# A change to a kernel

A Trainium2 kernel in raw Bass. Each change is traced through the code before it is run; then its result is given, and at the end why.

## The inputs

From the reference program:

~~~python
kernel_name = 'mk_perceiver_d1_seqx_r2_d7e19f'
~~~

The reference program's inputs, by name, type and shape:

~~~text
x: float32 [64, 32, 2048]
ctx_4096: float32 [64, 257, 2048]
L0_attn_Wq: float32 [2048, 64, 32]
L0_attn_bq: float32 [64, 32]
L0_attn_Wk: float32 [2048, 64, 1]
L0_attn_bk: float32 [64, 1]
L0_attn_Wv: float32 [2048, 64, 1]
L0_attn_bv: float32 [64, 1]
L0_ffn_weight_q3: int32 [131072, 32]
L0_ffn_weight_ranges: float16 [131072, 2]
L0_ffn_bias: float16 [2048]
~~~

## The kernel

This version passes the check below. Parts that the changes do not touch are left out, as marked.

~~~python
# ... lines 1 to 10 stand in the diff
P = 128
EPS = 1e-5
LO = 2048.0
def wait(eng, sem, value):
    if isinstance(value, int) and value <= 0:
# ... lines 16 to 19 left out
def at(eng, value):
    return value if isinstance(value, int) else eng.snap(value)
def late(i, turns):
    return not isinstance(i, int) or i >= turns
# ... lines 24 to 30 left out
def build(nc, x, ctx_kv, Wq, bq, Wk, bk, Wv, bv, q3, ranges, bias, out):
    B, Q, D = x.shape
    K = ctx_kv.shape[1]
    DH, H = Wq.shape[1], Wq.shape[2]
    NB = P // Q
    NT = B // NB
    DC = D // P
    KC = K // P
    DB = D // 512
    CPB = 512 // P
    NW = 3 * DH
    GROUP = q3.shape[1]
    G = D // GROUP
    assert K == KC * P + 1 and D == DH * H and NT % 2 == 0
    x_tok = x.rearrange("b q d -> (b q) d")
    out_tok = out.rearrange("b q d -> (b q) d")
    x2_dram = nc.dram_tensor("x2_scratch", (B * Q, D), F32).ap()
    with ExitStack() as ctx:
        def sb(name, shape, dt):
            return ctx.enter_context(nc.sbuf_tensor(name, shape, dt))
        def sem(name):
            return ctx.enter_context(nc.semaphore(name))
# ... lines 53 to 61 stand in the diff
    link(nc.gpsimd.tensor_tensor(v, stats[:, 1:2], eps, ALU.add))
    link(nc.gpsimd.tensor_tensor(y, v, minus_half, ALU.pow))
    link(nc.gpsimd.tensor_tensor(a, y, y, ALU.mult))
    link(nc.gpsimd.tensor_tensor(a, a, v, ALU.mult))
    link(nc.gpsimd.tensor_tensor(a, a, minus_half, ALU.mult))
    link(nc.gpsimd.tensor_tensor(a, a, three_halves, ALU.add))
    link(nc.gpsimd.tensor_tensor(r, y, a, ALU.mult))
    link(nc.gpsimd.tensor_tensor(a, stats[:, 0:1], r, ALU.mult))
    return nc.gpsimd.tensor_tensor(nb, a, minus_one, ALU.mult)
# ... lines 71 to 87 stand in the diff
            return ctx.enter_context(nc.sbuf_tensor(name, shape, dt))
        def psum(name, shape):
# ... lines 90 to 112 stand in the diff
        mv2 = sb("mv2", [P, 2])
        nf1 = sb("nf1", [P, 5])
        nf2 = sb("nf2", [P, 5])
        s_last = sb("s_last", [P, 2])
# ... lines 117 to 127 stand in the diff
        qkv_sums = psum("qkv_sums", [P, 512])
        x_loaded = [sem(f"x_loaded{n}") for n in range(2)]
        last_loaded = [sem(f"last_loaded{n}") for n in range(2)]
        keys_loaded = [sem(f"keys_loaded{n}") for n in range(DB + 1)]
        w_loaded = [sem(f"w_loaded{n}") for n in range(WRING)]
# ... lines 133 to 153 left out
        residual_ready = sem("residual_ready")
# ... lines 155 to 162 left out
        x2_stored = [sem(f"x2_stored{n}") for n in range(2)]
# ... lines 164 to 199 left out
        def _(sp):
            def load_x(i, p, freed=0):
                row0 = at(sp, i * P)
                wait(sp, residual_ready, freed)
                sp.dma_start(xa[:, p, :], x_tok[bass.ds(row0, P), :]).then_inc(x_loaded[p], 16)
            def load_last(i, p):
                batch = [at(sp, i * NB + b) for b in range(NB)]
                wait(sp, residual_ready, i - 1)
# ... lines 208 to 217 left out
            def load_first(i, p):
                batch = [at(sp, i * NB + b) for b in range(NB)]
                wait(sp, pv_filled, i * DB - DB)
                pass_by(sp, sp_passed)
                load_block(i, p, 0, batch)
            def load_others(i, p):
                batch = [at(sp, i * NB + b) for b in range(NB)]
                for n, d in enumerate(PV_ORDER[:-1]):
                    wait(sp, pv_filled, i * DB + (n + 1 - DB))
                    pass_by(sp, sp_passed)
                    load_block(i, p, d, batch)
            def store_x2(m, p):
                row0 = at(sp, m * P)
                wait(sp, x2_ready, m + 1)
                sp.dma_start(x2_dram[bass.ds(row0, P), :], xb[:, p, :]).then_inc(x2_stored[p], 16)
# ... lines 233 to 239 left out
            def tile(i, p):
                if late(i, 2):
                    store_x2(i - 2, p)
                if not isinstance(i, int) or i + 1 < NT:
                    load_others(i + 1, 1 - p)
                if not isinstance(i, int) or i + 2 < NT:
                    load_x(i + 2, p, freed=i + 1)
# ... lines 247 to 256 stand in the diff
                wait(pe, bank_emptied[s], n - 1)
                for j, block_in in enumerate(blocks):
                    mm = nc.tensor.transpose(bank[s][:, j * P:(j + 1) * P], block_in, ident[:])
                mm.then_inc(bank_full[s], 1)
# ... lines 261 to 263 left out
            def turn_chunk(i, p, c):
                block_slot = slot(c // CPB, p)
                if c % CPB == 0:
                    pe.wait_ge(keys_loaded[block_slot], keys_landed(i, p, c // CPB))
                for h in range(2):
                    turn(pair_use(i, c // 2), 2 * (c % 2) + h,
                         [keys[:, block_slot, 2 * h + b, kc, (c % CPB) * P:(c % CPB + 1) * P]
                          for b in range(2) for kc in range(KC)])
            def score_chunk(i, c):
# ... lines 273 to 278 left out
                for b in range(NB):
                    mm = nc.tensor.matmul(scores[b * Q:(b + 1) * Q, 0:K0], xn1T[:, c, b * Q:(b + 1) * Q],
                                          keysT[:, c % 4, b, :], start=(c == 0), stop=(c == DC - 1))
                mm.then_inc(chunk_scored, 1)
            def project(i):
# ... lines 284 to 286 left out
                for c in range(DC):
                    mm = nc.tensor.matmul(qkv_sums[:, 0:NW], xn2T[:, c, :], wqkv[:, c, :],
                                          start=(c == 0), stop=(c == DC - 1))
                mm.then_inc(qkv_done, 1)
# ... lines 291 to 297 left out
            def tile(i, p):
# ... lines 299 to 307 left out
                if isinstance(i, int) and i == 1:
                    pe.wait_ge(w_summed, DC)
# ... lines 310 to 314 left out
                for kc in range(KC):
                    mm = nc.tensor.transpose(scores[:, kc * P:(kc + 1) * P], probs[:, kc * P:(kc + 1) * P],
                                             ident[:])
                mm.then_inc(probsT_done, 1)
                pe.wait_ge(probsT_read, i + 1)
                for n, d in enumerate(PV_ORDER):
                    wait(pe, pv_emptied, i * DB + (n - 1))
                    for kc in range(KC):
                        for b in range(NB):
                            mm = nc.tensor.matmul(pvb[n % 2][b * Q:(b + 1) * Q, :],
# ... lines 325 to 327 left out
                    mm.then_inc(pv_filled, 1)
            pe.wait_ge(consts_ready, CONSTS_READY)
            turn_ahead(0, 0)
            tiles(pe, tile)
            pe.wait_ge(xn2_ready, NT)
# ... lines 333 to 335 left out
        def _(act):
# ... lines 337 to 342 left out
            def exp_slice(m, s):
                act.wait_ge(prod_ready, m * NS + (s + 1))
                nc.scalar.activation(prod[:, s], prod[:, s], ACT.Exp, scale=SCALE).then_inc(exp_ready, 1)
            def empty_chunk(i, c):
                wait(act, chunk_scored, i * DC + (c - 3))
# ... lines 348 to 350 left out
            def tile(i, p):
                for c in range(DC):
# ... lines 353 to 356 left out
                    if c in EXP_AFTER and late(i, 2):
                        exp_slice(i - 2, EXP_AFTER.index(c))
                act.wait_ge(negmax_ready, i + 1)
                wait(act, probsT_done, i)
                nc.scalar.activation(probs[:], scores[:, 0:K0], ACT.Exp, bias=row[:, 1:2],
                                     accum_out=row[:, 2:3]).then_inc(probs_ready, 1)
                nc.scalar.activation(row[:, 3:4], s_last[:, p:p + 1], ACT.Exp, bias=row[:, 1:2]).then_inc(probs_ready, 1)
                if not isinstance(i, int) or i + 1 < NT:
                    empty_tokens(xn1_use(i + 1), xn1T)
                act.wait_ge(probsT_done, i + 1)
                nc.scalar.copy(probsT[:].rearrange("p c n -> p (c n)"), scores[:, 0:K0]).then_inc(probsT_read, 1)
                if not isinstance(i, int) or i + 1 < NT:
                    empty_chunk(i + 1, 0)
                    empty_chunk(i + 1, 1)
            empty_tokens(xn1_use(0), xn1T)
# ... lines 372 to 381 stand in the diff
                dve.wait_ge(x_loaded[p], landed(i, p))
                wait(dve, factors1_ready, i)
                for d in range(DB):
                    nc.vector.bn_stats(bn1[:, d], xa[:, p, d * 512:(d + 1) * 512]).then_inc(bn1_step, 1)
                dve.wait_ge(bn1_step, (i + 1) * DB)
                pass_by(dve, dve_passed)
                nc.vector.bn_aggr(mv1[:], bn1[:].rearrange("p d s -> p (d s)")).then_inc(stats1_ready, 1)
            def normalise(i, factors_ready, xn_ready, target, source, factors):
                dve.wait_ge(factors_ready, i + 1)
                nc.vector.tensor_scalar(target, source, factors[:, 3:4], factors[:, 4:5], ALU.mult,
                                        ALU.add).then_inc(xn_ready, 1)
            def qkv_out(i, p):
                q, k = qkv[:, p, 0:DH], qkv[:, p, DH:2 * DH]
                dve.wait_ge(qkv_done, i)
                nc.vector.tensor_tensor(qkv[:, p], qkv_sums[:, 0:NW], bias_qkv[:], ALU.add).then_inc(qkv_read, 1)
                dve.wait_ge(qkv_read, i)
                nc.vector.tensor_reduce(kext[:, 0:1], k, AX.X, ALU.max).then_inc(ext_step, 1)
                nc.vector.tensor_reduce(kext[:, 1:2], k, AX.X, ALU.min).then_inc(ext_step, 1)
                dve.wait_ge(ext_step, i * 2)
                nc.vector.tensor_scalar(qlow[:], q, kext[:, 1:2], None, ALU.mult).then_inc(top_step, 1)
                dve.wait_ge(top_step, i)
                nc.vector.scalar_tensor_tensor(top[:, p], q, kext[:, 0:1], qlow[:],
                                               ALU.mult, ALU.max).then_inc(top_ready, 1)
            def sum_probs(m, s):
                dve.wait_ge(exp_ready, m * NS + (s + 1))
                nc.vector.tensor_reduce(den[:, s * DS:(s + 1) * DS], prod[:, s], AX.X,
                                        ALU.add).then_inc(den_ready, 1)
            def sum_weighted(m, s):
                dve.wait_ge(weighted_ready, m * NS + (s + 1))
                nc.vector.tensor_reduce(num[:, s * DS:(s + 1) * DS], prod[:, s], AX.X,
                                        ALU.add).then_inc(num_ready, 1)
            def finish_self(m):
                dve.wait_ge(den_ready, m * NS + NS)
                nc.vector.reciprocal(rden[:], den[:]).then_inc(rden_step, 1)
                dve.wait_ge(rden_step, m + 1)
                dve.wait_ge(num_ready, m * NS + NS)
                nc.vector.tensor_tensor(o[:], num[:], rden[:], ALU.mult).then_inc(o_ready, 1)
            def sum_heads(c):
                dve.wait_ge(w_loaded[c % WRING], 16 * (c // WRING + 1))
                nc.vector.tensor_reduce(wqkv[:, c, 0:DH],
                                        wstage[c % WRING].rearrange("p (d h) -> p d h", h=H),
                                        AX.X, ALU.add).then_inc(w_summed, 1)
            def score_last(i, p):
                dve.wait_ge(last_loaded[p], i * (8 * NB) + (16 - 8 * p) * NB)
# ... lines 426 to 429 left out
            def tile(i, p):
# ... lines 431 to 458 left out
                dve.wait_ge(chunk_scored, (i + 1) * DC)
# ... lines 460 to 462 left out
                nc.vector.tensor_scalar(row[:, 1:2], row[:, 0:1], s_last[:, p:p + 1], -1.0, ALU.max,
                                        ALU.mult).then_inc(negmax_ready, 1)
                dve.wait_ge(probs_ready, (i + 1) * 2)
                link(nc.vector.tensor_tensor(row[:, 4:5], row[:, 2:3], row[:, 3:4], ALU.add))
                link(nc.vector.reciprocal(row[:, 5:6], row[:, 4:5]))
                link(nc.vector.tensor_tensor(row[:, 6:7], row[:, 3:4], row[:, 5:6], ALU.mult))
                if late(i, 2):
                    dve.wait_ge(x2_stored[p], landed(i - 2, p))
                nc.vector.scalar_tensor_tensor(xb[:, p, :], last[:, p, :], row[:, 6:7], xa[:, p, :], ALU.mult,
                                               ALU.add).then_inc(residual_ready, 1)
                if isinstance(i, int) and i == 1:
                    qkv_out(i, 0)
                dve.wait_ge(residual_ready, i + 1)
                wait(dve, factors2_ready, i)
                for n, d in enumerate(PV_ORDER):
                    part = xb[:, p, d * 512:(d + 1) * 512]
                    dve.wait_ge(pv_filled, i * DB + (n + 1))
                    nc.vector.scalar_tensor_tensor(part, pvb[n % 2][:], row[:, 5:6], part, ALU.mult,
                                                   ALU.add).then_inc(pv_emptied, 1)
                    dve.wait_ge(pv_emptied, i * DB + (n + 1))
                    nc.vector.bn_stats(bn2[:, d], part).then_inc(bn2_step, 1)
# ... lines 484 to 489 stand in the diff
                    score_last(1, 1)
                dve.wait_ge(last_scored, i + 2 if more else NT)
                normalise(i, factors2_ready, xn2_ready, xn[:], xb[:, p, :], nf2)
            stats1(0, 0)
            normalise(0, factors1_ready, xn1_ready, xn[:], xa[:, 0, :], nf1)
            score_last(0, 0)
            dve.wait_ge(small_loaded, 48)
            nc.vector.tensor_reduce(bias_qkv[:, 0:DH], xb[:, 0, :].rearrange("p (d h) -> p d h", h=H), AX.X,
# ... lines 498 to 511 stand in the diff
                link = chain(pool, step, i * NORM_LINKS)
                pool.wait_ge(stats_ready, i + 1)
                wait(pool, xn_ready, i)
                norm_factors(nc, pool, link, mv, nf, consts).then_inc(factors_ready, 1)
            def product(m, p, s):
                n = m * NS + (s + 1)
                S = prod[:, s]
                nc.gpsimd.tensor_tensor(S, qkv[:, p, s * DS:(s + 1) * DS].unsqueeze(2).broadcast_to((P, DS, DH)),
                                        qkv[:, p, DH:2 * DH].unsqueeze(1).broadcast_to((P, DS, DH)),
                                        ALU.mult).then_inc(outer_step, 1)
                pool.wait_ge(outer_step, n)
                nc.gpsimd.tensor_tensor(S, S, top[:, p, s * DS:(s + 1) * DS].unsqueeze(2)
                                        .broadcast_to((P, DS, DH)), ALU.subtract).then_inc(prod_ready, 1)
            def weigh(m, p, s):
                pool.wait_ge(den_ready, m * NS + (s + 1))
                S = prod[:, s]
                nc.gpsimd.tensor_tensor(S, S, qkv[:, p, 2 * DH:3 * DH].unsqueeze(1).broadcast_to((P, DS, DH)),
                                        ALU.mult).then_inc(weighted_ready, 1)
            def products(m, p, slices):
                pool.wait_ge(top_ready, m + 1)
                for s in slices:
                    product(m, p, s)
            def add_self(m, p):
                pool.wait_ge(o_ready, m + 1)
                rows = xb[:, p, :].rearrange("p (d h) -> p d h", h=H)
                nc.gpsimd.tensor_tensor(rows, rows,
                                        o[:].unsqueeze(2).broadcast_to((P, DH, H)),
                                        ALU.add).then_inc(x2_ready, 1)
# ... lines 540 to 547 left out
            nc.gpsimd.memset(ident[:], 0.0).then_inc(consts_ready, 1)
            for n, value in enumerate(NORM_CONSTS):
                nc.gpsimd.memset(consts[:, n:n + 1], value).then_inc(consts_ready, 1)
            pool.wait_ge(consts_ready, CONSTS_READY - 1)
            nc.gpsimd.affine_select(out=ident[:], in_=ident[:], compare_op=ALU.not_equal, fill=1.0, base=0,
                                    pattern=[[-1, P]], channel_multiplier=1).then_inc(consts_ready, 1)
# ... lines 554 to 559 left out
            def load_w(c):
                wait(pool, w_summed, c - WRING + 1)
                pool.dma_start(wstage[c % WRING], Wq[c * P:(c + 1) * P].rearrange("p d h -> p (d h)")
                               ).then_inc(w_loaded[c % WRING], 16)
            factors(0, norm1_step, mv1, nf1, stats1_ready, factors1_ready, xn1_ready)
            factors(1, norm1_step, mv1, nf1, stats1_ready, factors1_ready, xn1_ready)
            pool.dma_start(wqkv[:, :, DH:2 * DH], Wk.rearrange("(c p) d o -> p c (d o)", p=P)
                           ).then_inc(wkv_loaded, 16)
            pool.dma_start(wqkv[:, :, 2 * DH:3 * DH], Wv.rearrange("(c p) d o -> p c (d o)", p=P)
# ... lines 569 to 573 left out
            for c in range(WRING, DC):
                load_w(c)
            products(0, 0, (0, 1))
            factors(1, norm2_step, mv2, nf2, stats2_ready, factors2_ready, xn2_ready)
            products(0, 0, (2, 3))
            with pool.Fori(1, NT // 2 - 1) as j:
                tile(j * 2, 0)
# ... lines 581 to 609 stand in the diff
        bn3 = sb("bn3", [P, DB, 6])
        mv3 = sb("mv3", [P, 2])
# ... lines 612 to 626 stand in the diff
        small_ready = sem("small_ready")
        bn3_step = sem("bn3_step")
        dve_passed3 = sem("dve_passed3")
        stats3_ready = sem("stats3_ready")
        norm3_step = sem("norm3_step")
# ... lines 632 to 637 stand in the diff
        def tiles(eng, tile):
            with eng.Fori(1, NT // 2 - 1) as j:
                tile(j * 2, 0)
                tile(j * 2 + 1, 1)
            tile(NT - 2, 0)
            tile(NT - 1, 1)
        def more(i):
            return not isinstance(i, int) or i + 1 < NT
        def landed(i, p):
            return i * 8 + (16 - 8 * p)
        def rows_use(t):
            return t + 1 if t < TPB else t + 3
        def token_use(i):
            return TPB + 1 + i if isinstance(i, int) and i < 2 else i + (OT + 1)
# ... lines 652 to 658 stand in the diff
                    sp.wait_ge(*freed)
                sp.dma_start(x2[:, p, :], x2_dram[bass.ds(row0, P), :]).then_inc(x2_loaded[p], 16)
            def store(i, p, count):
                row0 = at(sp, i * P)
# ... lines 663 to 682 stand in the diff
                store(i - 1, 1 - p, i * DB)
                if more(i):
                    load_x2(i + 1, 1 - p, freed=(out_stored[1 - p], landed(i - 1, 1 - p)))
            tiles(sp, tile)
            store(NT - 1, 1, NT * DB)
            for p in range(2):
                sp.wait_ge(out_stored[p], 16 * (NT // 2))
        @block.tensor
        def _(pe):
            def turn(n, s, blocks):
                wait(pe, turned_emptied[s], n - 1)
                for j, block_in in enumerate(blocks):
                    mm = nc.tensor.transpose(bank[s][:, j * P:(j + 1) * P], block_in, ident[:])
                mm.then_inc(turned_full[s], 1)
            def turn_tokens(i):
                pe.wait_ge(xn3_ready, i + 1)
# ... lines 699 to 716 stand in the diff
                turn_rows(t)
            turn_tokens(0)
            turn_tokens(1)
            for d in range(DB):
                for u in range(4):
                    pe.wait_ge(turned_emptied[u], rows_use(TPB * (d + 1) - 1))
                for p in range(2):
                    pe.wait_ge(small_ready, p + 1)
                    product(p, d, (2 * d + p) % DB, 2 * d + p)
                    if d + 1 < DB:
                        turn_rows(TPB * (d + 1) + 2 * p)
                        turn_rows(TPB * (d + 1) + 2 * p + 1)
            turn_tokens(2)
            def tile(i, p):
                pe.wait_ge(small_ready, i + 1)
                for d in range(DB):
                    if d == 2 and more(i):
                        turn_tokens(i + 1)
                    product(p, d, d, i * DB + d)
            tiles(pe, tile)
        @block.scalar
        def _(act):
            def token_high(i, p):
                for u in range(4):
                    act.wait_ge(turned_full[u], token_use(i))
# ... lines 742 to 750 stand in the diff
                rows_high(t)
            token_high(0, 0)
# ... lines 753 to 758 stand in the diff
                    token_high(i + 1, 1 - p)
            tiles(act, tile)
        @block.vector
        def _(dve):
            def stats(i, p):
                dve.wait_ge(x2_loaded[p], landed(i, p))
                wait(dve, factors3_ready, i)
                for d in range(DB):
                    nc.vector.bn_stats(bn3[:, d], x2[:, p, d * 512:(d + 1) * 512]).then_inc(bn3_step, 1)
                dve.wait_ge(bn3_step, (i + 1) * DB)
                pass_by(dve, dve_passed3)
                nc.vector.bn_aggr(mv3[:], bn3[:].rearrange("p d s -> p (d s)")).then_inc(stats3_ready, 1)
            def normalise(i, p):
                dve.wait_ge(factors3_ready, i + 1)
                if late(i, 1):
                    dve.wait_ge(turned_full[3], token_use(i - 1) if isinstance(i, int) else i + OT)
                nc.vector.tensor_scalar(xn3[:], x2[:, p, :], nf3[:, 3:4], nf3[:, 4:5], ALU.mult,
                                        ALU.add).then_inc(xn3_ready, 1)
            def token_low(i, p):
                for u in range(4):
                    dve.wait_ge(high_ready, 4 * (token_use(i) - 1) + u + 1 if isinstance(i, int)
                                else i * 4 + (4 * OT + u + 1))
                    part = slice(4 * u, 4 * u + 4)
                    nc.vector.tensor_tensor(x_low[:, p, part, :].rearrange("p c n -> p (c n)"), bank[u][:],
                                            x_high[:, p, part, :].rearrange("p c n -> p (c n)"),
# ... lines 784 to 815 stand in the diff
                    if t == 0:
                        normalise(0, 0)
# ... lines 818 to 820 left out
            for d in range(DB):
                for p in range(2):
# ... lines 823 to 830 stand in the diff
            stats(2, 0)
            normalise(2, 0)
            token_low(2, 0)
            def tile(i, p):
# ... lines 835 to 838 left out
                for d in range(DB):
                    if d == 2 and more(i):
                        token_low(i + 1, 1 - p)
                    add_residual(p, d, d, i * DB + (d + 1))
            tiles(dve, tile)
        @block.gpsimd
        def _(pool):
            def factors(i):
                link = chain(pool, norm3_step, i * NORM_LINKS)
                pool.wait_ge(stats3_ready, i + 1)
                wait(pool, xn3_ready, i)
                norm_factors(nc, pool, link, mv3, nf3, consts).then_inc(factors3_ready, 1)
# ... lines 851 to 874 stand in the diff
                if more(i):
                    factors(i + 1)
                    add_bias(i + 1, 1 - p)
# ... lines 878 to 880 left out
def kernel(**inputs):
    import numpy as np
    import concourse.bacc as bacc
    from concourse.bass_utils import run_bass_kernel_spmd
# ... lines 885 to 894 left out
~~~

## The check

Each version is built for the chip and then run in the instruction-level simulator with its race detector on. The run must end, and the outputs must be finite and agree with the reference within bounds. A version can fail by a data race, a semaphore race, a deadlock, NaN or inf, wrong values, a read of memory that it has not written, or a refusal by the build. The simulator fills memory that was never written with NaN and refuses most reads of bytes that still belong to an earlier tile. The race detector takes semaphore waits and drains, with what follows from them, as order. Queue order serves between TensorE's matmuls and transposes, except in the row-tile case below; on another engine it does not order a compute instruction's write after an earlier compute instruction's read, whatever the distance. It also counts as data races, when nothing orders them, two engines on one PSUM bank and 32-partition quadrant, reads included; two matmuls from different row tiles of one tiling mode into one bank and quadrant; and two Pool instructions in which different Q7 cores both read or both write the same 16 partitions, the cores being counted from each operand's start partition. A wait on an engine's compute instruction covers its earlier compute instructions. Most reads of SBUF or PSUM bytes last written under another tensor's name are refused, padding included.

## Change 1, to the kernel above

~~~diff
--- before.py
+++ after.py
@@ -1,10 +1,13 @@
 from contextlib import ExitStack
+from types import SimpleNamespace
 import concourse.bass as bass
 from concourse import mybir
 F32 = mybir.dt.float32
 F16 = mybir.dt.float16
 BF16 = mybir.dt.bfloat16
 I32 = mybir.dt.int32
+NS = 4
+LEVELS = 7.0
 ALU = mybir.AluOpType
 ACT = mybir.ActivationFunctionType
 AX = mybir.AxisListType
@@ -53,9 +56,52 @@
         ident = sb("ident", [P, P], F32)
         consts = sb("consts", [P, len(NORM_CONSTS)], F32)
         consts_ready = sem("consts_ready")
-        attention(nc, ident, consts, consts_ready, x_tok, ctx_kv, Wq, bq, Wk, bk, Wv, bv, x2_dram,
-                  NT, NB, Q, D, DC, KC, DB, CPB, DH, H, NW)
-        feed_forward(nc, ident, consts, x2_dram, q3, ranges, bias, out_tok, NT, D, DC, DB, CPB, GROUP, G)
+        OT = D // P
+        xa = sb("xa", [P, 2, D], F32)
+        last = sb("last", [P, 2, D], F32)
+        xb = sb("xb", [P, 2, D], F32)
+        prod = sb("prod", [P, 2 * D], F32)
+        xn1T = sb("xn1T", [P, DC, P], F32)
+        steps = xn1T[:].rearrange("p c n -> p (c n)")
+        shared = SimpleNamespace(
+            xa=xa, x2=xa,
+            last=last, w_nat=last,
+            xb=xb, w_low_last=xb[:].rearrange("p a d -> p (a d)").bitcast(F16)
+                               .rearrange("p (c n) -> p c n", n=512),
+            prod=prod[:].rearrange("p (s q k) -> p s q k", s=NS, k=DH),
+            w_high_last=prod[:].bitcast(F16).rearrange("p (c n) -> p c n", n=512),
+            xn1T=xn1T,
+            step_of=steps[:, 0:OT * G].rearrange("p (t g) -> p t g", g=G),
+            least_of=steps[:, OT * G:2 * OT * G].rearrange("p (t g) -> p t g", g=G),
+            rng=xa[:, 0, :].bitcast(F16)[:, 0:OT * G * 2].rearrange("p (t g r) -> p t g r", g=G, r=2),
+            qkv=sb("qkv", [P, 2, 3 * DH], F32),
+            top=sb("top", [P, 2, DH], F32),
+            den=sb("den", [P, DH], F32),
+            num=sb("num", [P, DH], F32),
+            rden=sb("rden", [P, DH], F32),
+            o=sb("o", [P, DH], F32),
+            q_rows=q3.rearrange("(t p g) r -> t p (g r)", p=P, g=G),
+            ranges=ranges.rearrange("(t p g) r -> p t g r", p=P, g=G),
+            rng_loaded=sem("rng_loaded"),
+            rows_loaded=[sem(f"rows_loaded{n}") for n in range(2)],
+            range_step=sem("range_step"),
+            ranges_ready=sem("ranges_ready"),
+            scaled=sem("scaled"),
+            w_ready=sem("w_ready"))
+        attention(nc, ident, consts, consts_ready, x_tok, ctx_kv, Wq, bq, Wk, bk, Wv, bv, x2_dram, shared,
+                  NT, NB, Q, D, DC, KC, DB, CPB, DH, H, NW, GROUP, G)
+        feed_forward(nc, ident, consts, x2_dram, bias, out_tok, shared, NT, D, DC, DB, CPB, DH, H, GROUP, G)
+def scale_rows(nc, dve, w, t, GROUP, G):
+    dve.wait_ge(w.rows_loaded[t % 2], 16 * (t // 2 + 1))
+    nc.vector.tensor_tensor(w.w_nat[:, t % 2, :].rearrange("p (g r) -> p g r", r=GROUP),
+                            w.w_nat[:, t % 2, :].bitcast(I32).rearrange("p (g r) -> p g r", r=GROUP),
+                            w.step_of[:, t, :].unsqueeze(2).broadcast_to((P, G, GROUP)),
+                            ALU.mult).then_inc(w.scaled, 1)
+def add_least(nc, pool, w, t, GROUP, G):
+    pool.wait_ge(w.scaled, t + 1)
+    rows = w.w_nat[:, t % 2, :].rearrange("p (g r) -> p g r", r=GROUP)
+    nc.gpsimd.tensor_tensor(rows, rows, w.least_of[:, t, :].unsqueeze(2).broadcast_to((P, G, GROUP)),
+                            ALU.add).then_inc(w.w_ready, 1)
 def norm_factors(nc, pool, link, stats, factors, consts):
     v, y, a, r, nb = (factors[:, n:n + 1] for n in range(5))
     minus_half, eps, three_halves, minus_one = (consts[:, n:n + 1] for n in range(4))
@@ -71,17 +117,16 @@
 NORM_LINKS = 8
 NORM_CONSTS = (-0.5, EPS, 1.5, -1.0)
 CONSTS_READY = 6
-def attention(nc, ident, consts, consts_ready, x_tok, ctx_kv, Wq, bq, Wk, bk, Wv, bv, x2_dram,
-              NT, NB, Q, D, DC, KC, DB, CPB, DH, H, NW):
+def attention(nc, ident, consts, consts_ready, x_tok, ctx_kv, Wq, bq, Wk, bk, Wv, bv, x2_dram, shared,
+              NT, NB, Q, D, DC, KC, DB, CPB, DH, H, NW, GROUP, G):
     SCALE = float(DH) ** -0.5
-    NS = 4
     DS = DH // NS
     K0 = KC * P
     WRING = 3
     XN2_PAIR = 4
     PROJECT_AT = 8
     PV_ORDER = tuple(range(1, DB)) + (0,)
-    EXP_AFTER = (2, 3, 4, 5)
+    EXP_AFTER = (1, 3, 5, 7)
     W_EARLY = 3
     with ExitStack() as ctx:
         def sb(name, shape, dt=F32):
@@ -90,23 +135,19 @@
             return ctx.enter_context(nc.psum_tensor(name, shape, F32))
         def sem(name):
             return ctx.enter_context(nc.semaphore(name))
+        xa, xb, xn1T, last, prod = shared.xa, shared.xb, shared.xn1T, shared.last, shared.prod
+        qkv, top, den, num, rden, o = shared.qkv, shared.top, shared.den, shared.num, shared.rden, shared.o
         keys = sb("keys", [P, DB + 1, NB, KC, 512])
-        last = sb("last", [P, 2, D])
-        xa = sb("xa", [P, 2, D])
-        xb = sb("xb", [P, 2, D])
         xn = sb("xn", [P, D])
-        xn1T = sb("xn1T", [P, DC, P])
         xn2T = sb("xn2T", [P, DC, P])
         keysT = sb("keysT", [P, 4, NB, K0])
         wqkv = sb("wqkv", [P, DC, NW])
         bias_qkv = sb("bias_qkv", [P, NW])
-        prod = sb("prod", [P, NS, DS, DH])
         wstage = [xb[:, 1, :]] + [prod[:, 2 * h:2 * h + 2].rearrange("p s q k -> p (s q k)")
                                          for h in range(2)]
         junk = sb("junk", [P, D], BF16)
         probs = sb("probs", [P, K0])
         probsT = sb("probsT", [P, KC, P])
-        qkv = sb("qkv", [P, 2, NW])
         bn1 = sb("bn1", [P, DB, 6])
         bn2 = sb("bn2", [P, DB, 6])
         mv1 = sb("mv1", [P, 2])
@@ -117,11 +158,6 @@
         row = sb("row", [P, 8])
         kext = sb("kext", [P, 2])
         qlow = sb("qlow", [P, DH])
-        top = sb("top", [P, 2, DH])
-        den = sb("den", [P, DH])
-        num = sb("num", [P, DH])
-        rden = sb("rden", [P, DH])
-        o = sb("o", [P, DH])
         bank = [psum(f"bank{n}", [P, 512]) for n in range(4)]
         scores = psum("scores", [P, 512])
         pvb = [psum(f"pv{n}", [P, 512]) for n in range(2)]
@@ -247,10 +283,13 @@
                     load_last(i + 2, p)
                     load_first(i + 2, p)
             tiles(sp, tile)
-            store_x2(NT - 2, 0)
-            store_x2(NT - 1, 1)
+            sp.wait_ge(residual_ready, NT - 1)
+            sp.dma_start(shared.rng, shared.ranges).then_inc(shared.rng_loaded, 16)
+            sp.dma_start(last[:, 0, :].bitcast(I32), shared.q_rows[0]).then_inc(shared.rows_loaded[0], 16)
+            sp.wait_ge(residual_ready, NT)
+            sp.dma_start(last[:, 1, :].bitcast(I32), shared.q_rows[1]).then_inc(shared.rows_loaded[1], 16)
             for p in range(2):
-                sp.wait_ge(x2_stored[p], 16 * (NT // 2))
+                sp.wait_ge(x2_stored[p], 16 * (NT // 2 - 1))
         @block.tensor
         def _(pe):
             def turn(n, s, blocks):
@@ -372,10 +411,9 @@
             empty_chunk(0, 0)
             empty_chunk(0, 1)
             tiles(act, tile)
+            for s in range(NS):
+                exp_slice(NT - 2, s)
             empty_tokens(xn2_use(NT), xn2T)
-            for m in (NT - 2, NT - 1):
-                for s in range(NS):
-                    exp_slice(m, s)
         @block.vector
         def _(dve):
             def stats1(i, p):
@@ -484,6 +522,15 @@
                 dve.wait_ge(bn2_step, (i + 1) * DB)
                 pass_by(dve, dve_passed)
                 nc.vector.bn_aggr(mv2[:], bn2[:].rearrange("p d s -> p (d s)")).then_inc(stats2_ready, 1)
+                if isinstance(i, int) and i == NT - 1:
+                    dve.wait_ge(shared.rng_loaded, 16)
+                    nc.vector.tensor_tensor(shared.step_of, shared.rng[:, :, :, 1], shared.rng[:, :, :, 0],
+                                            ALU.subtract).then_inc(shared.range_step, 1)
+                    nc.vector.tensor_scalar(shared.least_of, shared.rng[:, :, :, 0], LO, None,
+                                            ALU.mult).then_inc(shared.ranges_ready, 1)
+                    dve.wait_ge(shared.range_step, 1)
+                    nc.vector.tensor_scalar(shared.step_of, shared.step_of, LO / LEVELS, None,
+                                            ALU.mult).then_inc(shared.ranges_ready, 1)
                 if more:
                     dve.wait_ge(bank_full[3], xn1_use(i + 1))
                 if isinstance(i, int) and i == 0:
@@ -498,14 +545,15 @@
                                     ALU.add).then_inc(bias_step, 1)
             dve.wait_ge(bias_step, 1)
             tiles(dve, tile)
-            for m in (NT - 2, NT - 1):
-                for s in range(NS):
-                    sum_probs(m, s)
-                for s in range(NS):
-                    sum_weighted(m, s)
-                finish_self(m)
-                if m == NT - 2:
-                    qkv_out(NT, 1)
+            dve.wait_ge(shared.ranges_ready, 2)
+            scale_rows(nc, dve, shared, 0, GROUP, G)
+            for s in range(NS):
+                sum_probs(NT - 2, s)
+            scale_rows(nc, dve, shared, 1, GROUP, G)
+            for s in range(NS):
+                sum_weighted(NT - 2, s)
+            finish_self(NT - 2)
+            qkv_out(NT, 1)
         @block.gpsimd
         def _(pool):
             def factors(i, step, mv, nf, stats_ready, factors_ready, xn_ready):
@@ -581,29 +629,31 @@
                 tile(j * 2 + 1, 1)
             tile(NT - 2, 0)
             tile(NT - 1, 1)
-            for m, p in ((NT - 2, 0), (NT - 1, 1)):
-                if m == NT - 1:
-                    products(m, p, range(NS))
-                for s in range(NS):
-                    weigh(m, p, s)
-                add_self(m, p)
-def feed_forward(nc, ident, consts, x2_dram, q3, ranges, bias, out_tok, NT, D, DC, DB, CPB, GROUP, G):
-    LEVELS = 7.0
+            add_least(nc, pool, shared, 0, GROUP, G)
+            for s in range(NS):
+                weigh(NT - 2, 0, s)
+def feed_forward(nc, ident, consts, x2_dram, bias, out_tok, shared, NT, D, DC, DB, CPB, DH, H, GROUP, G):
+    SCALE = float(DH) ** -0.5
+    DS = DH // NS
+    SELF_ADDS = (5, 10)
+    SELF_PRODUCTS = (5, 6, 7, 8)
+    SELF_EXPS = (5, 6, 7, 8)
+    SELF_SUMS = {5: (0,), 6: (1,), 7: (2,), 8: (3,), 9: (4, 5, 6, 7)}
+    SELF_WEIGHS = {9: (0, 1, 2, 3)}
+    SELF_FINISH = 9
     OT = D // P
     with ExitStack() as ctx:
         def sb(name, shape, dt=F32):
             return ctx.enter_context(nc.sbuf_tensor(name, shape, dt))
         def sem(name):
             return ctx.enter_context(nc.semaphore(name))
-        w_high = sb("w_high", [P, DC, D], F16)
-        w_low = sb("w_low", [P, DC, D], F16)
+        w_high = [sb(f"w_high{d}", [P, DC, 512], F16)[:] for d in range(DB - 1)] + [shared.w_high_last]
+        w_low = [sb(f"w_low{d}", [P, DC, 512], F16)[:] for d in range(DB - 1)] + [shared.w_low_last]
         bias_row = sb("bias_row", [P, D], F16)
-        w_nat = sb("w_nat", [P, 2, D])
-        x2 = sb("x2", [P, 2, D])
         xn3 = sb("xn3", [P, D])
-        rng = w_nat[:, 1, :].bitcast(F16)[:, 0:OT * G * 2].rearrange("p (t g r) -> p t g r", g=G, r=2)
-        step_of = sb("step_of", [P, OT, G])
-        least_of = sb("least_of", [P, OT, G])
+        w_nat, x2 = shared.w_nat, shared.x2
+        xb, qkv, top, prod = shared.xb, shared.qkv, shared.top, shared.prod
+        den, num, rden, o = shared.den, shared.num, shared.rden, shared.o
         x_high = sb("x_high", [P, 2, DC, P], F16)
         x_low = sb("x_low", [P, 2, DC, P], F16)
         x_small = sb("x_small", [P, 2, DC, P], F16)
@@ -612,15 +662,9 @@
         nf3 = sb("nf3", [P, 5])
         bank = [ctx.enter_context(nc.psum_tensor(f"turned{n}", [P, 512], F32)) for n in range(4)]
         y = [ctx.enter_context(nc.psum_tensor(f"y{n}", [P, 512], F32)) for n in range(DB)]
-        rng_loaded = sem("rng_loaded")
         bias_loaded = sem("bias_loaded")
-        w_loaded = [sem(f"rows_loaded{n}") for n in range(2)]
         x2_loaded = [sem(f"x2_loaded{n}") for n in range(2)]
         out_stored = [sem(f"out_stored{n}") for n in range(2)]
-        range_step = sem("range_step")
-        ranges_ready = sem("ranges_ready")
-        scaled = sem("scaled")
-        w_ready = sem("w_ready")
         turned_full = [sem(f"turned_full{n}") for n in range(4)]
         high_ready = sem("high_ready")
         turned_emptied = [sem(f"turned_emptied{n}") for n in range(4)]
@@ -632,6 +676,16 @@
         factors3_ready = sem("factors3_ready")
         xn3_ready = sem("xn3_ready")
         biased = sem("biased")
+        self_step = sem("self_step")
+        self_products = sem("self_products")
+        self_exps = sem("self_exps")
+        self_summed = sem("self_summed")
+        self_weighted = sem("self_weighted")
+        self_totals = sem("self_totals")
+        self_rden = sem("self_rden")
+        self_ready = sem("self_ready")
+        self_added = sem("self_added")
+        self_stored = sem("self_stored")
         y_filled = sem("y_filled")
         y_emptied = sem("y_emptied")
         TPB = CPB
@@ -652,7 +706,6 @@
         block = ctx.enter_context(nc.Block())
         @block.sync
         def _(sp):
-            q_rows = q3.rearrange("(t p g) r -> t p (g r)", p=P, g=G)
             def load_x2(i, p, freed=None):
                 row0 = at(sp, i * P)
                 if freed is not None:
@@ -663,20 +716,20 @@
                 sp.wait_ge(y_emptied, count)
                 sp.dma_start(out_tok[bass.ds(row0, P), :], x2[:, p, :]).then_inc(out_stored[p], 16)
             def load_rows(t):
-                if t == 1:
-                    sp.wait_ge(ranges_ready, 2)
-                elif t > 1:
-                    sp.wait_ge(turned_full[3], rows_use(t - 2))
-                sp.dma_start(w_nat[:, t % 2, :].bitcast(I32), q_rows[t]).then_inc(w_loaded[t % 2], 16)
-            sp.dma_start(rng.rearrange("p t g r -> p t (g r)"),
-                         ranges.rearrange("(t p g) r -> p t (g r)", p=P, g=G)).then_inc(rng_loaded, 16)
-            load_rows(0)
-            load_rows(1)
+                sp.wait_ge(turned_full[3], rows_use(t - 2))
+                sp.dma_start(w_nat[:, t % 2, :].bitcast(I32), shared.q_rows[t]
+                             ).then_inc(shared.rows_loaded[t % 2], 16)
+            def store_self(m, p):
+                sp.wait_ge(self_added, p + 1)
+                sp.dma_start(x2_dram[m * P:(m + 1) * P, :], xb[:, p, :]).then_inc(self_stored, 16)
             for p in range(2):
                 load_x2(p, p)
             sp.dma_start(bias_row[:], bias.unsqueeze(0).broadcast_to((P, D))).then_inc(bias_loaded, 16)
             for t in range(2, OT):
                 load_rows(t)
+                if t == SELF_ADDS[0]:
+                    store_self(NT - 2, 0)
+            store_self(NT - 1, 1)
             store(0, 0, 2 * DB - 1)
             load_x2(2, 0, freed=(out_stored[0], 16))
             def tile(i, p):
@@ -699,18 +752,17 @@
                 for u in range(4):
                     turn(token_use(i), u, [xn3[:, (4 * u + j) * P:(4 * u + j + 1) * P] for j in range(4)])
             def turn_rows(t):
-                pe.wait_ge(w_ready, t + 1)
+                pe.wait_ge(shared.w_ready, t + 1)
                 for u in range(4):
                     turn(rows_use(t), u, [w_nat[:, t % 2, (4 * u + j) * P:(4 * u + j + 1) * P] for j in range(4)])
             def product(p, d, bank_of, filled):
                 wait(pe, y_emptied, filled - (DB - 1))
-                cols = slice(d * 512, (d + 1) * 512)
                 for c in range(DC):
-                    nc.tensor.matmul(y[bank_of][:], x_high[:, p, c, :], w_high[:, c, cols],
+                    nc.tensor.matmul(y[bank_of][:], x_high[:, p, c, :], w_high[d][:, c, :],
                                      start=(c == 0), stop=False)
-                    nc.tensor.matmul(y[bank_of][:], x_low[:, p, c, :], w_high[:, c, cols],
+                    nc.tensor.matmul(y[bank_of][:], x_low[:, p, c, :], w_high[d][:, c, :],
                                      start=False, stop=False)
-                    mm = nc.tensor.matmul(y[bank_of][:], x_small[:, p, c, :], w_low[:, c, cols],
+                    mm = nc.tensor.matmul(y[bank_of][:], x_small[:, p, c, :], w_low[d][:, c, :],
                                           start=False, stop=(c == DC - 1))
                 mm.then_inc(y_filled, 1)
             for t in range(TPB):
@@ -742,9 +794,11 @@
                     nc.scalar.copy(x_high[:, p, 4 * u:4 * u + 4, :].rearrange("p c n -> p (c n)"),
                                    bank[u][:]).then_inc(high_ready, 1)
             def rows_high(t):
+                if t == OT - TPB:
+                    act.wait_ge(self_totals, NS)
                 for u in range(4):
                     act.wait_ge(turned_full[u], rows_use(t))
-                    nc.scalar.activation(w_high[:, 4 * u:4 * u + 4, t * P:(t + 1) * P],
+                    nc.scalar.activation(w_high[t // TPB][:, 4 * u:4 * u + 4, (t % TPB) * P:(t % TPB + 1) * P],
                                          bank[u][:].rearrange("p (c n) -> p c n", n=P), ACT.Copy,
                                          scale=1.0 / LO).then_inc(high_ready, 1)
             for t in range(TPB):
@@ -753,6 +807,10 @@
             token_high(1, 1)
             for t in range(TPB, OT):
                 rows_high(t)
+                if t in SELF_EXPS:
+                    s = SELF_EXPS.index(t)
+                    act.wait_ge(self_products, s + 1)
+                    nc.scalar.activation(prod[:, s], prod[:, s], ACT.Exp, scale=SCALE).then_inc(self_exps, 1)
             token_high(2, 0)
             def tile(i, p):
                 if more(i):
@@ -784,32 +842,39 @@
                                             ALU.subtract).then_inc(turned_emptied[u], 1)
                 nc.vector.tensor_scalar(x_small[:, p], x_high[:, p], 1.0 / LO, None,
                                         ALU.mult).then_inc(small_ready, 1)
-            def scale_rows(t):
-                dve.wait_ge(w_loaded[t % 2], 16 * (t // 2 + 1))
-                nc.vector.tensor_tensor(w_nat[:, t % 2, :].rearrange("p (g r) -> p g r", r=GROUP),
-                                        w_nat[:, t % 2, :].bitcast(I32).rearrange("p (g r) -> p g r", r=GROUP),
-                                        step_of[:, t, :].unsqueeze(2).broadcast_to((P, G, GROUP)),
-                                        ALU.mult).then_inc(scaled, 1)
             def rows_low(t):
+                if t == OT - TPB:
+                    dve.wait_ge(self_stored, 32)
                 for u in range(4):
-                    part = (slice(None), slice(4 * u, 4 * u + 4), slice(t * P, (t + 1) * P))
+                    part = (slice(None), slice(4 * u, 4 * u + 4), slice((t % TPB) * P, (t % TPB + 1) * P))
                     dve.wait_ge(high_ready, 4 * (rows_use(t) - 1) + u + 1)
-                    nc.vector.scalar_tensor_tensor(w_low[part], w_high[part], -LO,
+                    nc.vector.scalar_tensor_tensor(w_low[t // TPB][part], w_high[t // TPB][part], -LO,
                                                    bank[u][:].rearrange("p (c n) -> p c n", n=P),
                                                    ALU.mult, ALU.add).then_inc(turned_emptied[u], 1)
             def add_residual(p, d, bank_of, filled):
                 dve.wait_ge(y_filled, filled)
                 part = x2[:, p, d * 512:(d + 1) * 512]
                 nc.vector.tensor_tensor(part, y[bank_of][:], part, ALU.add).then_inc(y_emptied, 1)
-            dve.wait_ge(rng_loaded, 16)
-            nc.vector.tensor_tensor(step_of[:], rng[:, :, :, 1], rng[:, :, :, 0], ALU.subtract).then_inc(range_step, 1)
-            nc.vector.tensor_scalar(least_of[:], rng[:, :, :, 0], LO, None, ALU.mult).then_inc(ranges_ready, 1)
-            dve.wait_ge(range_step, 1)
-            nc.vector.tensor_scalar(step_of[:], step_of[:], LO / LEVELS, None, ALU.mult).then_inc(ranges_ready, 1)
-            dve.wait_ge(ranges_ready, 2)
-            scale_rows(0)
+            def sum_self(s):
+                if s < NS:
+                    dve.wait_ge(self_exps, s + 1)
+                    nc.vector.tensor_reduce(den[:, s * DS:(s + 1) * DS], prod[:, s], AX.X,
+                                            ALU.add).then_inc(self_summed, 1)
+                else:
+                    s -= NS
+                    dve.wait_ge(self_weighted, s + 1)
+                    nc.vector.tensor_reduce(num[:, s * DS:(s + 1) * DS], prod[:, s], AX.X,
+                                            ALU.add).then_inc(self_totals, 1)
+            def finish_self():
+                dve.wait_ge(self_summed, NS)
+                nc.vector.reciprocal(rden[:], den[:]).then_inc(self_rden, 1)
+                dve.wait_ge(self_rden, 1)
+                dve.wait_ge(self_totals, NS)
+                dve.wait_ge(self_added, 1)
+                nc.vector.tensor_tensor(o[:], num[:], rden[:], ALU.mult).then_inc(self_ready, 1)
             for t in range(TPB):
-                scale_rows(t + 1)
+                if t > 0:
+                    scale_rows(nc, dve, shared, t + 1, GROUP, G)
                 rows_low(t)
                 if t < 2:
                     stats(t, t)
@@ -823,8 +888,12 @@
                     if d + 1 < DB:
                         for t in (TPB * (d + 1) + 2 * p, TPB * (d + 1) + 2 * p + 1):
                             if t + 1 < OT:
-                                scale_rows(t + 1)
+                                scale_rows(nc, dve, shared, t + 1, GROUP, G)
                             rows_low(t)
+                            for s in SELF_SUMS.get(t, ()):
+                                sum_self(s)
+                            if t == SELF_FINISH:
+                                finish_self()
                     if d == 0:
                         dve.wait_ge(biased, p + 1)
                     add_residual(p, d, (2 * d + p) % DB, 2 * d + p + 1)
@@ -851,24 +920,42 @@
             def add_bias(i, p):
                 pool.wait_ge(xn3_ready, i + 1)
                 nc.gpsimd.tensor_tensor(x2[:, p, :], x2[:, p, :], bias_row[:], ALU.add).then_inc(biased, 1)
-            def add_least(t):
-                pool.wait_ge(scaled, t + 1)
-                rows = w_nat[:, t % 2, :].rearrange("p (g r) -> p g r", r=GROUP)
-                nc.gpsimd.tensor_tensor(rows, rows, least_of[:, t, :].unsqueeze(2).broadcast_to((P, G, GROUP)),
-                                        ALU.add).then_inc(w_ready, 1)
-            pool.wait_ge(ranges_ready, 2)
-            add_least(0)
-            add_least(1)
+            def add_self(p):
+                rows = xb[:, p, :].rearrange("p (d h) -> p d h", h=H)
+                nc.gpsimd.tensor_tensor(rows, rows, o[:].unsqueeze(2).broadcast_to((P, DH, H)),
+                                        ALU.add).then_inc(self_added, 1)
+            def product(s):
+                S = prod[:, s]
+                nc.gpsimd.tensor_tensor(S, qkv[:, 1, s * DS:(s + 1) * DS].unsqueeze(2).broadcast_to((P, DS, DH)),
+                                        qkv[:, 1, DH:2 * DH].unsqueeze(1).broadcast_to((P, DS, DH)),
+                                        ALU.mult).then_inc(self_step, 1)
+                pool.wait_ge(self_step, s + 1)
+                nc.gpsimd.tensor_tensor(S, S, top[:, 1, s * DS:(s + 1) * DS].unsqueeze(2)
+                                        .broadcast_to((P, DS, DH)), ALU.subtract).then_inc(self_products, 1)
+            def weigh(s):
+                pool.wait_ge(self_summed, s + 1)
+                S = prod[:, s]
+                nc.gpsimd.tensor_tensor(S, S, qkv[:, 1, 2 * DH:3 * DH].unsqueeze(1).broadcast_to((P, DS, DH)),
+                                        ALU.mult).then_inc(self_weighted, 1)
+            add_least(nc, pool, shared, 1, GROUP, G)
             factors(0)
-            add_least(2)
-            add_least(3)
+            add_least(nc, pool, shared, 2, GROUP, G)
             factors(1)
-            add_least(4)
-            pool.wait_ge(bias_loaded, 16)
-            add_bias(0, 0)
-            add_bias(1, 1)
-            for t in range(TPB + 1, OT):
-                add_least(t)
+            for t in range(3, OT):
+                add_least(nc, pool, shared, t, GROUP, G)
+                if t == 4:
+                    pool.wait_ge(bias_loaded, 16)
+                    add_bias(0, 0)
+                    add_bias(1, 1)
+                if t == SELF_ADDS[0]:
+                    add_self(0)
+                if t in SELF_PRODUCTS:
+                    product(SELF_PRODUCTS.index(t))
+                for s in SELF_WEIGHS.get(t, ()):
+                    weigh(s)
+                if t == SELF_ADDS[1]:
+                    pool.wait_ge(self_ready, 1)
+                    add_self(1)
             factors(2)
             add_bias(2, 0)
             def tile(i, p):
~~~

### Trace

1. The diff, hunk by hunk.
 - Imports, `NS`, `LEVELS`: constants move to module level.
 - `build`: `xa`, `last`, `xb`, `prod`, `xn1T`, `qkv`, `top`, `den`, `num`, `rden`, `o` become outer tensors. Views `x2`, `w_nat`, `w_low_last`, `w_high_last`, `step_of`, `least_of`, `rng` are laid over them, and some semaphores move out.
 - `scale_rows`, `add_least`: become shared functions.
 - `attention`: `EXP_AFTER` becomes (1, 3, 5, 7). The SP tail loads ranges and rows 0 and 1 instead of storing the last two tiles. The ACT, DVE and Pool tails lose tile NT-1's self-attention; DVE prepares the ranges.
 - `feed_forward`: weights become four column blocks, the last over `prod` and `xb`. Self-attention of NT-1 is spread over the row turns, with `store_self`, new `self_*` semaphores, and new waits in `rows_high` and `rows_low`.

2. Sizes. `turn_tokens` uses `4 * u + j` for 16 chunks, and four `turned` banks plus DB `y` banks fill eight PSUM banks at DB = 4. So D = 2048, DC = OT = 16, CPB = TPB = 4. The old `prod` was [P, NS, DS, DH], and `wstage` takes half of it as 2048 elements, so DH = 64, H = 32, NW = 192.

3. Does the second scope fit? In bytes per partition:
 - Outer: 512 + 16 + 49152 + 16384 + 8192 + 1536 + 512 + 1024 = 77328.
 - Inner: 49152 + 49152 + 4096 + 8192 + 24576 + 96 + 8 + 20 = 135292.
 - Total 212620, against 208 KiB = 212992. It fits by 372 if nothing else is resident; the Trainium skill's SBUF page gives 208 KiB as approximate.
 The views match: `prod[:].bitcast(F16)` has 8192 = 16 × 512 elements, and so has `xb`.

4. Do the attention tail's early loads hit live data? `sp.wait_ge(residual_ready, NT - 1)` follows tile NT-2's `scalar_tensor_tensor`, the last printed reader of `last[:, 0]` and `xa[:, 0]`. The slot 1 load waits for NT. `step_of` and `least_of` overwrite `xn1T` after `dve.wait_ge(chunk_scored, (i + 1) * DC)` at i = NT-1, so every scoring matmul has finished. DVE then waits `rng_loaded` 16. SP reaches that load after `store_x2(NT - 3, 1)`. DVE's own wait on `x2_stored[1]` comes before its residual in the same tile, so finishing NT-3 is already behind it. No cycle.

5. The attention tails. `scale_rows` 0 and 1 wait `ranges_ready` 2 and their rows; Pool's `add_least` 0 waits `scaled` 1. ACT's exponentials for NT-2 wait on products that the old tail also did not issue, so they come from Pool's tile. `sum_probs`, `weigh`, `sum_weighted` and `finish_self` keep their waits. SP's final wait, `16 * (NT // 2 - 1)`, matches stores only up to NT-3. The effect of `EXP_AFTER` on DVE's tile depends partly on left-out lines 431 to 458, which cannot be judged here.

6. First feed-forward trips. `w_ready` starts at 1, so PE turns row 0. Pool does `add_least` 1, `factors(0)`, `add_least` 2, `factors(1)`. The last waits `stats3_ready` 2, after DVE's `rows_low(1)`, which needs only `w_ready` 2. DVE then scales row 3 and Pool's `add_least` 3 follows. Moving `factors(1)` ahead of row 3 closes without a cycle.

7. Middle trip, t = 5 to 10.
 - Pool at 5: `add_least`, `add_self(0)`, `product(0)`. SP, after loading row 5, waits `self_added` 1; row 5 is already issued, so it is met.
 - ACT's exponential s waits `self_products` s + 1. DVE sums after `rows_low` 5 to 8.
 - Pool at 9 does `add_least` 9 before its four `weigh` calls, so PE can turn row 9. DVE then sums the weighted slices, waits `self_added` 1 before rewriting `o`, and raises `self_ready`.
 - Pool at 10 waits `self_ready` 1 and runs `add_self(1)`, so `self_added` reaches 2.
 These all move forward.

8. Is reuse of `prod` ordered? `rows_high(12)` waits `self_totals` 4, after DVE's last reads of all four slices. That closes it.

9. Is reuse of `xb` ordered, and can its wait be met? At t = OT - TPB = 12, `rows_low` runs `dve.wait_ge(self_stored, 32)`. Each store gives 16, so both stores are needed. The second is `store_self(NT - 1, 1)`, standing after the whole loop `for t in range(2, OT)`. SP must therefore first pass the wait of `load_rows(15)`, which is `sp.wait_ge(turned_full[3], rows_use(13))`, with rows_use(13) = 16.

10. Who raises `turned_full[3]` to 16? PE's `turn_rows(13)`, as use n = 16 of each bank. Each of its turns begins with `wait(pe, turned_emptied[s], n - 1)`, so 15 is needed. Uses 1 to 4 are rows 0 to 3, 5 and 6 are tokens 0 and 1, and 7 to 14 are rows 4 to 11. Use 15 is row 12, rows_use(12) = 15, and its emptying increment comes from the `scalar_tensor_tensor` of `rows_low(12)`, behind the wait of step 9. Tokens 2 come at use 19 and cannot supply it.

11. Can another path break the circle? `load_rows(14)` needs turned_full[3] of 15; row 12 can be turned once row 11 is emptied, so it passes. `load_rows(15)` then stops SP. PE stops at `turn_rows(13)`, u = 0, where `turned_emptied[0]` stays at 14. DVE stops in `rows_low(12)` with `self_stored` at 16. `add_self(1)` has long finished, but SP has not reached the store. SP waits for PE, PE for DVE, DVE for SP. The numbers are fixed, so every schedule ends here.

12. Weighing. The aliasing protections are otherwise ordered, and the space sum is tight but closes. The wait that protects `xb` needs a store queued behind a row load, and that load needs the very row emptying which the wait holds back. No earlier certain fault was found on the printed lines. The forecast is a hang in the feed-forward at row 12, with SP, PE and DVE stopped.

Verdict before the run: it deadlocks (chance of passing: 3 in 100).

### Result

The version deadlocked.

~~~text
DeadlockException: Deadlock detected!
simulate(): machine quiescent with 51 timeline(s) still parked — deadlock:
  core 0 I-4775: parked on SemWait { wait: SyncWait { sync_type: semaphore, id: 178, ant_name: Some("turned_full3"), wait_mode: sem_ge_imm, wait_value: Some(16), wait_reg: None }, receive_overhead_ns: 0 }
  core 0 I-5424: parked on SemWait { wait: SyncWait { sync_type: semaphore, id: 180, ant_name: Some("turned_emptied0"), wait_mode: sem_ge_imm, wait_value: Some(15), wait_reg: None }, receive_overhead_ns: 29 }
~~~

## Trying a fix

Steps 9 to 11 found it. Wait 16 on `turned_full3` is SP's in `load_rows(15)`; wait 15 on `turned_emptied0` is PE's in `turn_rows(13)`. The third party, DVE's `self_stored` wait for 32, needs the store queued behind that load, so the store must move forward.

~~~diff
--- before.py
+++ after.py
@@ -730,5 +730,6 @@
                 if t == SELF_ADDS[0]:
                     store_self(NT - 2, 0)
-            store_self(NT - 1, 1)
+                if t == SELF_ADDS[1]:
+                    store_self(NT - 1, 1)
             store(0, 0, 2 * DB - 1)
             load_x2(2, 0, freed=(out_stored[0], 16))
~~~

After `load_rows(10)`, `self_added` 2 needs `add_least(10)` and DVE's `finish_self` after `rows_low(9)`, neither of which needs row 11. Both stores can then raise `self_stored` to 32 before `rows_low(12)`, whose wait still protects `xb`. No count or space total changes. SP now stops before row 11, but nothing ahead of `add_self(1)` uses that row. The remaining risk is a race or wrong value that the deadlock hid. Chance of passing: 85 in 100.

The patched version passed the check.

The run confirms that with `store_self(NT - 1, 1)` after `load_rows(10)` the deadlock goes and no race or wrong value shows behind it; the patched version was not run on a chip. The patch cures the fault and keeps the whole change. It gives up issuing row 11's load ahead of the wait for `self_added` 2. By the counts, the store could also stand after `load_rows(11)` up to `load_rows(14)`.

## Why change 1 failed

The rule is the code's: a queue passes its waits in program order, and a wait whose count depends on work behind that same wait cannot be met. Before the change the low weights had their own tensor `w_low`, so `rows_low` needed no wait on a store, and SP stored both last tiles in the attention's tail. A chip's engines would stop on the same semaphores; the Trainium skill's page "Debugging Trainium Hangs" names an unsatisfiable set of semaphore waits as a cause of hangs.

The trace in hindsight. The forecast before the run was right. Steps 9 to 11 decided it, and they hold.

Steps 5 and 7 leaned on left-out lines or brief tracing. The patched version, which differs only in when SP issues the second store, shows that their remaining order and the tight space sum of step 3 pass the check.

To carry over. When a wait is added before reusing a buffer, find the queue position of the instruction that raises it, and check that every wait ahead of it on that queue can be met without the work now held back.
